# A change to a kernel

A Trainium2 kernel in raw Bass for eight cores. Each change is traced through the code before it is run; then its result is given, and at the end why.

## The inputs

From the reference program:

~~~python
kernel_name = 'mk_prb_d1_jaxref_r4_0fa56d'
~~~

The reference program's inputs, by name, type and shape, before any split over the cores:

~~~text
L0_attn_hidden_states: float32 [1, 2048, 512]
L0_attn_Wq: float32 [512, 512]
L0_attn_Wk: float32 [512, 512]
L0_attn_Wv: float32 [512, 512]
L0_attn_Wo: float32 [512, 512]
L0_attn_Wg1: float32 [16, 512]
L0_attn_Wg2: float32 [512, 16]
L0_attn_o_norm_weight: float32 [16]
L0_ffn_A: float32 [8, 64, 512]
L0_ffn_B: float32 [8, 512, 64]
L0_ffn_Wr: float32 [8, 512]
L0_ffn_br: float32 [8]
~~~

## The kernel

This version passes the check below. Parts that the changes do not touch are left out, as marked.

~~~python
from contextlib import ExitStack
import numpy as np
import concourse.bass as bass
from concourse import mybir
CORES = 8
P = 128
S = 2048
D = 512
NH = 32
HD = 16
HH = HD // 2
CH = 64
NCH = S // CH
# ... lines 14 to 16 left out
KT = D // P
ST = S // P
BW = 512
NB = S // BW
NQ = S // CORES
QT = NQ // P
VW = HD + 1
NPART = 3
SLOTS = 6
KR = SLOTS * HD
PART_ROWS = ((0, 3 * HD), (3 * HD, 5 * HD), (5 * HD, 6 * HD))
RING = 4
HB = 4
NHB = NH // HB
# ... lines 31 to 41 stand in the diff
AX = mybir.AxisListType
Q_AT = {"C": 0, "D": CH, "B": 2 * CH, "A": 3 * CH}
KEYS = {"A": (192, 512), "B": (128, 1024), "C": (64, 1536), "D": (0, 2048)}
RUN0 = [("B", i) for i in range(2)] + [("C", i) for i in range(3)]
RUN1 = [("A", 0)] + [("D", i) for i in range(4)]
NP_ = len(RUN0)
assert all(KEYS[q][1] == BW * sum(1 for r in RUN0 + RUN1 if r[0] == q) for q in "ABCD")
# ... lines 49 to 58 left out
GROUPS = [[[1, 2], [3, 4]], [[5, 0, 9], [6, 7, 10]], [[8, 11, 12, 13], [14, 15]]]
NG = len(GROUPS)
# ... lines 61 to 77 left out
TURN_BANK = 6
# ... lines 79 to 92 left out
def unit_width(u):
    return BW if UNITS[u][0] else NQ
# ... lines 95 to 97 left out
def merge_after(h):
    if h in (NH - HB, NH):
        return h // HB - 1
    if HB < h < NH - HB and h % HB == 2:
        return h // HB - 1
    return None
assert [merge_after(_h) for _h in range(NH + 1) if merge_after(_h) is not None] == list(range(NHB))
def gates_at(h):
    bt = (h + 7) // HB
    return bt if (h + 7) % HB == 0 and 2 <= bt < NHB else None
S1_USES = []
for _h in range(NH):
    for _n in range(NP_):
        if _n == 2 and _h >= 2 and gates_at(_h - 2) is not None:
            S1_USES.append(("gates", gates_at(_h - 2)))
        S1_USES.append((_h, _n))
def s1_at(h, n):
    return S1_USES.index((h, n))
MISC_USES = [("low rank", 0), ("km turned", 0), ("km ordered", 0), ("logits", 0), ("km turned", 1), ("km ordered", 1), ("gates", 0), ("gates", 1), ("masks", 0),
             ("max", 0)]
for _h in range(NH + 1):
    if 1 <= _h + 1 < NH:
        MISC_USES.append(("max", _h + 1))
    if merge_after(_h) is not None:
# ... lines 122 to 124 left out
def masks_at(h):
    return misc_at("masks", 0) if h < HB else misc_at("max", h - 2)
def rows_of(h):
    return (h, h + 2) if h and HB <= h + 2 < NH else (h,)
def build(nc, x, xt, xq, wqkv, wlr, wg2, wo, wa, wb, onorm, br, rope, ropeq, krows, cbias, fut, perm, identf, identb, tri,
          own, pick, sel, means, out):
    q_parts = nc.dram_tensor("q_parts", (NPART, NH, HD, NQ), BF16, kind="Internal").ap()
    k_parts = nc.dram_tensor("k_parts", (NPART, NH, HD, S), BF16, kind="Internal").ap()
    m_parts = nc.dram_tensor("m_parts", (NH, HD, NPART, NCH), BF16, kind="Internal").ap()
# ... lines 134 to 136 left out
    with ExitStack() as ctx:
        def sb(name, shape, dt):
            return ctx.enter_context(nc.sbuf_tensor(name, shape, dt))
        def sem(name):
            return ctx.enter_context(nc.semaphore(name))
        ps = ctx.enter_context(nc.psum_tensor("ps", [P, 8, BW], F32))
# ... lines 143 to 145 left out
        def carve(stage, words):
            at = place[stage]
            place[stage] = at + words
            assert place[stage] <= ARENA, (stage, place)
            return arena[:, at:at + words]
        xh = sb("xh", [P, 2, KT, BW], F32R)
        xl = sb("xl", [P, 2, KT, BW], F32R)
        wh = sb("wh", [P, 2, KT, D], F32R)
        wl = sb("wl", [P, 2, KT, D], F32R)
        xnq = sb("xnq", [P, KT, NQ], F32)
        idf = sb("idf", [P, P], F32)
# ... lines 157 to 162 left out
        lr = sb("lr", [P, NQ], F32)
# ... lines 164 to 166 left out
        qstack = sb("qstack", [P, NH, NQ], BF16)
        mstack = sb("mstack", [P, NH, NCH], BF16)
        maskq = sb("maskq", [P, NH, QT, NCH], BF16)
        raw = vall[:, 0:2 * KT * D].rearrange("p (w k n) -> p w k n", w=2, k=KT)
        tokens = qstack[:].rearrange("p h c -> p (h c)").bitcast(F32).rearrange("p (s t d) -> p s t d", s=2, d=D)
        x_sb, xt_sb = tokens[:, 0], tokens[:, 1]
        early = vall[:, 2 * KT * D:4 * KT * D].rearrange("p (s t d) -> p s t d", s=2, d=D)
# ... lines 174 to 178 left out
        wq_sb = carve("A", KT * D).rearrange("p (k n) -> p k n", k=KT)
# ... lines 180 to 183 left out
        csq = carve("A", 2 * NQ).rearrange("p (k c) -> p k c", k=2)
# ... lines 185 to 196 left out
        wg2_sb = carve("A", D)
# ... lines 198 to 205 left out
        stage = carve("B", 2 * HB * NQ).rearrange("p (s c) -> p s c", s=2 * HB)
        sq_first = carve("B", KT * NQ)
        hw = sq_first.rearrange("p (t n) -> p t n", t=QT)
        assert place["B"] == KT * D + 4 * 2 * BW
        sig = carve("B", KT * NQ).rearrange("p (k c) -> p k c", k=KT)
        merged = carve("B", 2 * NQ).rearrange("p (s c) -> p s c", s=2)
        GW = NCH + TOPK
        gate = carve("B", HB * QT * GW).rearrange("p (h t c) -> p h t c", h=HB, t=QT)
        ghit = carve("B", HB * QT * GW).rearrange("p (h t c) -> p h t c", h=HB, t=QT)
        top8 = carve("B", HB * QT * 8).rearrange("p (h t c) -> p h t c", h=HB, t=QT)
# ... lines 216 to 218 left out
        means_sb = carve("B", 2 * 32).rearrange("p (s k) -> p s k", s=2)
        onorm_sb = carve("B", 2)
        scratch = carve("B", 1)
        norm = carve("B", QT * NH).rearrange("p (t n) -> p t n", t=QT)
        wo_sb = carve("B", KT * D).rearrange("p (k n) -> p k n", k=KT)
        xres = carve("B", QT * D).rearrange("p (t d) -> p t d", t=QT)
        u_sb = carve("B", KT * NQ).rearrange("p (k c) -> p k c", k=KT)
        assert place["B"] >= 8704 + 2 * NPART * BW
        wb_sb = carve("B", KT * D).rearrange("p (k n) -> p k n", k=KT)
        esum = carve("B", QT * D).rearrange("p (t d) -> p t d", t=QT)
        hm = stage[:, 0:KT, :]
        late = qstack[:].rearrange("p h c -> p (h c)").bitcast(F32)
# ... lines 231 to 237 stand in the diff
        woh, wol = wh[:, 1], wl[:, 1]
        zh, zl = xh[:, 1, :, 0:NQ], xl[:, 1, :, 0:NQ]
        ld_x = [sem(f"ld_x{i}") for i in range(NB)]
        ld_xt = [sem(f"ld_xt_{i}") for i in range(2)]
        ld_xt0 = [sem(f"ld_xt0_{i}") for i in range(KT)]
        mean_set = sem("mean_set")
        w_mean = sem("w_mean")
# ... lines 245 to 297 left out
        s1_read = sem("s1_read")
# ... lines 299 to 301 left out
        exp_done = sem("exp_done")
# ... lines 303 to 311 left out
        hm_done = sem("hm_done")
        g_done = sem("g_done")
        sig_done = sem("sig_done")
        e_done = sem("e_done")
        e_read = sem("e_read")
        res_ready = sem("res_ready")
        sq_done = sem("sq_done")
# ... lines 319 to 331 stand in the diff
        wo_high = sem("wo_high")
        wo_split = sem("wo_split")
        o_done = sem("o_done")
        o_read = sem("o_read")
        st_o = sem("st_o")
        def pbank(u, half):
            return ps[:, 2 + (2 * u + half) % 4, 0:unit_width(u)]
        S1 = [ps[:, b, :] for b in range(2)]
        def s2_pair(i):
            b = 2 + 2 * (i % 2)
            return ps[:, b:b + 2, :].rearrange("p b c -> p (b c)")
        PV = ps[:, 6, 0:NQ]
        MISC = ps[:, 7, :]
        MISCB = MISC.bitcast(BF16)
        block = ctx.enter_context(nc.Block())
        def lowest(ops, eng, v):
# ... lines 348 to 350 left out
            ops.tensor_tensor(parts[:, v % 4, :, 2, 0:wd], rot[:, v % 4, :, 0:wd], parts[:, v % 4, :, 1, 0:wd],
                              ALU.subtract).then_inc(lo_done, 1)
        def residual(ops, eng, v):
# ... lines 354 to 358 left out
            ops.tensor_tensor(rot[:, v % 4, :, 0:wd], rot[:, v % 4, :, 0:wd], parts[:, v % 4, :, 0, 0:wd],
                              ALU.subtract).then_inc(res_done, 1)
        def masked(ops, eng, bt):
            eng.wait_ge(tk_step, 3 * bt + 3)
            mq = maskq[:, HB * bt:HB * bt + HB, :, :]
            ops.tensor_scalar(mq, ghit[:, :, :, 0:NCH], HIT, MASK, ALU.is_lt, ALU.mult).then_inc(mk_step, 1)
            eng.wait_ge(mk_step, bt + 1)
            ops.tensor_tensor(mq, mq, fut_sb[:].unsqueeze(1).broadcast_to((P, HB, QT, NCH)), ALU.add).then_inc(mask_ready, 1)
        @block.sync
        def _(sp):
# ... lines 369 to 382 left out
            sp.dma_start(idf[:], identf).then_inc(ld_id, 16)
# ... lines 384 to 390 left out
            sp.dma_start(wg2_sb[0:HD, :], wg2).then_inc(ld_gate, 16)
# ... lines 392 to 401 left out
            def load_parts(dst, src, done):
                for a, (r0, r1) in enumerate(PART_ROWS):
                    n = (r1 - r0) // HD
                    sp.dma_start(dst[r0:r1], src[a].unsqueeze(1).broadcast_to((HD, n) + tuple(src.shape[2:]))).then_inc(done, 16)
# ... lines 406 to 430 left out
            def load_means(g):
                sp.wait_ge(st_km[g], 16)
                for a, (r0, r1) in enumerate(PART_ROWS):
                    n = (r1 - r0) // HD
# ... lines 435 to 437 left out
            def load_queries(g):
                for s, n in slot_uses(0, g):
                    sp.wait_ge(st_part[s], 32 * n)
                for r0, r1 in PART_ROWS:
                    n = (r1 - r0) // HD
# ... lines 443 to 454 left out
            sp.dma_start(kstack[KR:P, :, :], krows.unsqueeze(1).broadcast_to((NCH, RING, S))).then_inc(ld_rows, 16)
# ... lines 456 to 474 left out
            sp.dma_start(xres, xqr).then_inc(ld_res, 16)
            for dst, src in ((sel_sb, sel), (means_sb, means), (onorm_sb, onorm), (wo_sb, wo)):
                sp.dma_start(dst, src).then_inc(ld_b, 16)
            for h in range(NH - RING):
                sp.wait_ge(s2_done, NG * (h + 1))
                load_stack(h + RING)
            for t in range(QT):
                sp.wait_ge(o_read, t + 1)
                sp.dma_start(outr[:, t, :], osb[:, t, :]).then_inc(st_o, 16)
            sp.wait_ge(st_o, 16 * QT)
        @block.tensor
        def _(pe):
# ... lines 487 to 549 left out
            def v_tile(t):
                n, at = t // 4, t % 4 * P
# ... lines 552 to 575 left out
            def gate_products(dst, bt):
                for r in range(HB):
                    for t in range(QT):
                        h, at = HB * bt + r, (QT * r + t) * NCH
# ... lines 580 to 582 left out
            def first_gates(bt):
                misc_free("gates", bt)
                pe.wait_ge(ld_m[0], 96)
                gate_products(MISC, bt).then_inc(misc_done, 1)
            def gates(bt):
                i = s1_at("gates", bt)
                wait(pe, s1_read, i - 1)
# ... lines 590 to 593 left out
            def first_masks():
                pe.wait_ge(mask_ready, 1)
                misc_free("masks", 0)
                for h in range(HB):
                    for t in range(QT):
                        at = (QT * h + t) * P
                        mm = pe.transpose(MISCB[KR:P, at:at + P], maskq[:, h, t, :], idb[:], tile_position=(0, KR))
                mm.then_inc(misc_done, 1)
            def max_rows(h):
                heads = rows_of(h)
                pe.wait_ge(mask_ready, heads[-1] // HB + 1)
                pe.wait_ge(mx_ready, h + 1)
                misc_free("max", h)
                for n, i in enumerate(heads):
                    for t in range(QT):
                        at = (QT * n + t) * P
                        mm = pe.transpose(MISCB[KR:P, at:at + P], maskq[:, i, t, :], idb[:], tile_position=(0, KR))
                mm.then_inc(misc_done, 1)
            def merge(bt):
                pe.wait_ge(pv_read, HB * (bt + 1))
# ... lines 614 to 618 left out
            def piece(h, n):
                i = s1_at(h, n)
                wait(pe, s1_read, i - 1)
# ... lines 622 to 626 left out
                for quad in range(4):
                    q, r = (RUN0, RUN1)[quad // 2][n]
                    at, o = 32 * quad, S1[i % 2][32 * quad:32 * quad + 32, :]
# ... lines 630 to 632 left out
                for quad in range(4):
                    at, o = 32 * quad, S1[i % 2][32 * quad:32 * quad + 32, :]
# ... lines 635 to 637 left out
            def scores(h, g):
                i = NG * h + g
                wait(pe, exp_done, i - 1)
# ... lines 641 to 652 left out
            def values(h, g):
                i = NG * h + g
                pe.wait_ge(exp_done, i + 1)
# ... lines 656 to 662 left out
            def turn_means(g):
                pe.wait_ge(ks_done, key_sums_before(UNITS.index((1, g, NB - 1)) + 1))
                misc_free("km turned", g)
                for i in range(2 * g, 2 * g + 2):
                    mm = pe.transpose(MISC[0:NCH, i * P:(i + 1) * P], ksum[:, i, :], idf[:])
                mm.then_inc(misc_done, 1)
            def order_means(g):
                misc_free("km ordered", g)
                for i in range(2 * g, 2 * g + 2):
                    mm = pe.matmul(MISC[:, i * NCH:(i + 1) * NCH], kmT[0:NCH, i * P:(i + 1) * P], perm_sb[0:NCH, :],
# ... lines 673 to 677 left out
            def gate_factor():
                pe.wait_ge(proj_read, NU)
                pe.wait_ge(ld_gate, 32)
                for j in range(KT):
                    pe.matmul(ps[:, 2 + j // 2, (j % 2) * NQ:(j % 2 + 1) * NQ], wg2_sb[0:HD, j * P:(j + 1) * P], lr[0:HD, :],
# ... lines 683 to 728 left out
            def expert(t):
# ... lines 730 to 732 left out
                for k in range(KT):
                    if t == 0:
                        pe.wait_ge(wa_split, k + 1)
                    for a, b in ((xnh, wah), (xnh, wal), (xnl, wah)):
                        mm = pe.matmul(ps[:, 2 + t, :], a[:, k, t * P:(t + 1) * P], b[:, k, :],
                                       start=(k == 0 and a is xnh and b is wah), stop=(k == KT - 1 and a is xnl))
                mm.then_inc(h_done, 1)
            def turn_hidden(t):
                pe.wait_ge(hw_done, t + 1)
                for j in range(KT):
                    mm = pe.transpose(ps[:, 4 + t, j * P:(j + 1) * P], hw[:, t, j * P:(j + 1) * P], idf[:])
                mm.then_inc(ht_done, 1)
            def expert_output(t, k):
# ... lines 746 to 748 left out
                mm = pe.matmul(ps[:, 4 + t, :], hm[:, k, t * P:(t + 1) * P], wb_sb[:, k, :], start=(k == 0), stop=(k == KT - 1))
# ... lines 750 to 766 left out
            expert_output(0, 3)
            max_rows(0)
            piece(1, 1)
            expert_output(1, 0)
            piece(1, 2)
            expert_output(1, 1)
            piece(1, 3)
# ... lines 774 to 810 stand in the diff
                if h + 2 < NH:
                    piece(h + 2, 0)
                if h >= 1:
                    values(h - 1, 1)
                if h + 2 < NH:
# ... lines 816 to 821 stand in the diff
                    scores(h, 1)
                    scores(h, 2)
                if h + 2 < NH:
                    piece(h + 2, 2)
                if h + 1 < NH:
# ... lines 827 to 837 stand in the diff
                    piece(h + 2, 4)
                if merge_after(h) is not None:
# ... lines 840 to 853 stand in the diff
                act.wait_ge(ln_step, 3 * n + 3)
                nc.scalar.activation(rstd[:, n, :], rstd[:, n, :], ACT.Sqrt).then_inc(ln_sqrt, 1)
            def token_high(b, k):
                if b == 0:
                    act.wait_ge(ld_xt0[k], 16)
                else:
                    act.wait_ge(ld_xt[b % 2], 16 * ((b + 1) // 2))
                if b > 1 and k == 0:
                    act.wait_ge(v_done, 4 * (b - 1))
                nc.scalar.copy(xh[:, b % 2, k, :], xt_of(b)[:, k, :]).then_inc(xh_done, 1)
            def weight_high(k):
                act.wait_ge(w_centred, k + 1)
                nc.scalar.copy(wh[:, 0, k, :], raw[:, 0, k, :]).then_inc(wh_done, 1)
            def query_rows():
                act.wait_ge(tp_done, 1)
                turned = ps[:, TURN_BANK:TURN_BANK + 2, :].rearrange("p b (k c) -> p (b k) c", c=NQ)
                nc.scalar.copy(xnq[:, :, 0:CH], turned[:, :, CH:2 * CH])
                nc.scalar.copy(xnq[:, :, CH:2 * CH], turned[:, :, 0:CH])
                nc.scalar.copy(xnq[:, :, 2 * CH:NQ], turned[:, :, 2 * CH:NQ]).then_inc(xnq_ready, 1)
            def v_copy(t):
# ... lines 874 to 878 left out
                nc.scalar.activation(v4[:, :, t, 0:HD], ps[:, V_BANKS[t % len(V_BANKS)], :].rearrange("p (h d) -> p h d", h=NH),
                                     ACT.Copy, scale=rstd[:, t // 4, t % 4:t % 4 + 1]).then_inc(v_read, 1)
            def high(u):
# ... lines 882 to 885 left out
                nc.scalar.copy(parts[:, u % 4, :, 0, 0:wd], rot[:, u % 4, :, 0:wd]).then_inc(hi_done, 1)
            def middle(u):
                wd = unit_width(u)
                act.wait_ge(res_done, u + 1)
                nc.scalar.copy(parts[:, u % 4, :, 1, 0:wd], rot[:, u % 4, :, 0:wd]).then_inc(mid_done, 1)
            act.wait_ge(mean_set, 1)
            nc.scalar.activation(mv[:, 0, 0:1], mean_sb[:, 0:1], ACT.Sqrt).then_inc(sqrt_loaded, 1)
# ... lines 893 to 896 left out
            for i in range(2):
                act.wait_ge(w_centred, KT + i + 1)
                nc.scalar.copy(wh[:, 1, 2 * i:2 * i + 2, :].rearrange("p k n -> p (k n)"),
# ... lines 900 to 932 left out
            nc.scalar.copy(lr[0:24, :], MISC[0:24, 0:NQ]).then_inc(misc_read, 1)
            def turned_means(g):
                act.wait_ge(misc_done, misc_at("km turned", g) + 1)
                nc.scalar.copy(kmT[0:NCH, 2 * g * P:(2 * g + 2) * P], MISC[0:NCH, 2 * g * P:(2 * g + 2) * P]).then_inc(misc_read, 1)
# ... lines 937 to 948 left out
            nc.scalar.copy(xnh, xnq[:]).then_inc(xn_high, 1)
            v_copy(10)
            v_copy(11)
            nc.scalar.copy(wah, wa_sb).then_inc(wa_high, 1)
            act.wait_ge(rt_step, 3)
            nc.scalar.activation(lexp, lexp, ACT.Exp).then_inc(rt_exp, 1)
            for i in range(2):
                act.wait_ge(g_done, 2 * i + 2)
                nc.scalar.activation(sig[:, 2 * i:2 * i + 2, :].rearrange("p k c -> p (k c)"), ps[:, 2 + i, :],
# ... lines 958 to 960 left out
            def first_mask_rows():
                act.wait_ge(misc_done, misc_at("masks", 0) + 1)
                nc.scalar.copy(qstack[KR:P, 0:HB, :].rearrange("p h c -> p (h c)"), MISCB[KR:P, :]).then_inc(misc_read, 1)
            def max_rows(h):
                act.wait_ge(misc_done, misc_at("max", h) + 1)
                heads = rows_of(h)
                nc.scalar.copy(qstack[KR:P, h:heads[-1] + 1:2, :],
                               MISCB[KR:P, 0:NQ * len(heads)].rearrange("p (h c) -> p h c", c=NQ)).then_inc(misc_read, 1)
            def hidden(i):
                act.wait_ge(ht_done, i + 1)
                nc.scalar.copy(hm[:, :, i * P:(i + 1) * P], ps[:, 4 + i, :].rearrange("p (k c) -> p k c", k=KT)).then_inc(hm_done, 1)
            def expert_sums(t):
                act.wait_ge(e_done, t + 1)
                nc.scalar.copy(esum[:, t, :], ps[:, 4 + t, :]).then_inc(e_read, 1)
            first_mask_rows()
            act.wait_ge(b_init, 1)
            nc.scalar.activation(scratch, idf[:, 0:1], ACT.Exp)
# ... lines 978 to 982 left out
            def exponential(h, g):
                i = NG * h + g
                act.wait_ge(s2_done, i + 1)
                wait(act, pv_done, i - PROBS + 1)
                nc.scalar.activation(prob[:, i % PROBS, 0:WIDTH[g]], s2_pair(i)[:, 0:WIDTH[g]], ACT.Exp,
                                     scale=float(HD) ** -0.5).then_inc(exp_done, 1)
            def evacuate(h):
                act.wait_ge(pv_done, NG * (h + 1))
                if h >= 2 * HB:
                    act.wait_ge(misc_done, misc_at("merge", h // HB - 2) + 1)
                nc.scalar.copy(stage[:, h % (2 * HB), :], PV).then_inc(pv_read, 1)
# ... lines 994 to 1007 stand in the diff
                if h and merge_after(h - 1) is not None:
                    merged_rows(merge_after(h - 1))
# ... lines 1010 to 1016 stand in the diff
                    max_rows(h + 1)
# ... lines 1018 to 1033 stand in the diff
                dve.wait_ge(w_mean, 1)
                nc.vector.tensor_tensor(raw[:, 0, k, :], raw[:, 0, k, :], ps[:, W_MEAN[0], :], ALU.subtract).then_inc(w_centred, 1)
            def centre_pair(i):
                dve.wait_ge(w_mean, 2)
                nc.vector.tensor_tensor(raw[:, 1, 2 * i:2 * i + 2, :], raw[:, 1, 2 * i:2 * i + 2, :],
                                        ps[:, W_MEAN[1], :].unsqueeze(1).broadcast_to((P, 2, D)), ALU.subtract).then_inc(w_centred, 1)
            def statistics(n):
                dve.wait_ge(ld_x[n], 16)
                for t in range(4):
                    cp = nc.vector.bn_stats(stats[:, t, :], x_of(n)[:, t, :])
                cp.then_inc(ln_step, 1)
                dve.wait_ge(ln_step, 3 * n + 1)
                for t in range(4):
                    cp = nc.vector.bn_aggr(mv[:, t, :], stats[:, t, :])
                cp.then_inc(ln_step, 1)
                dve.wait_ge(ln_step, 3 * n + 2)
                nc.vector.tensor_scalar(rstd[:, n, :], mv[:, :, 1], LN_EPS, None, ALU.add).then_inc(ln_step, 1)
            def inverse_deviations(n):
                dve.wait_ge(ln_sqrt, n + 1)
                nc.vector.reciprocal(rstd[:, n, :], rstd[:, n, :]).then_inc(ln_inv, 1)
            def normalise_queries():
                dve.wait_ge(ln_inv, 1)
                for t in range(QT):
                    cp = nc.vector.tensor_scalar(x_sb[:, t, :], x_sb[:, t, :], mv[:, t, 0:1], rstd[:, 0, t:t + 1],
                                                 ALU.subtract, ALU.mult)
                cp.then_inc(xq_ready, 1)
            def fold(n):
                dve.wait_ge(ld_rope[n % 2], 16 * (n // 2 + 1))
                dve.wait_ge(spread_done, n + 1)
                nc.vector.tensor_tensor(cs[:, n % 2], cs[:, n % 2], ps[:, ROW_BANK, :].unsqueeze(1).broadcast_to((P, 2, BW)),
                                        ALU.mult).then_inc(folded, 1)
            def route():
# ... lines 1066 to 1069 left out
                nc.vector.tensor_tensor(
                    lg[:, :, 0:NE], MISC[:, 0:48].rearrange("p (t r) -> p t r", t=QT)[:, :, 16:16 + NE],
                    br_sb.unsqueeze(1).broadcast_to((P, QT, NE)), ALU.add).then_inc(misc_read, 1)
# ... lines 1073 to 1075 left out
                for t in range(QT):
                    cp = nc.vector.match_replace(lghit[:, t, :], lmax8[:, t, :], lg[:, t, :], HIT)
                cp.then_inc(rt_step, 1)
                nc.vector.tensor_tensor(lexp, lg[:, :, 0:NE], lmax8[:, :, 0:1].broadcast_to((P, QT, NE)),
                                        ALU.subtract).then_inc(rt_step, 1)
            def route_weight():
                dve.wait_ge(rt_exp, 1)
                nc.vector.tensor_reduce(lsum, lexp, AX.X, ALU.add).then_inc(rt_step, 1)
                dve.wait_ge(rt_step, 4)
                nc.vector.tensor_scalar(lsum, lsum, float(RANK), None, ALU.mult).then_inc(rt_step, 1)
                dve.wait_ge(rt_step, 5)
                nc.vector.reciprocal(lsum, lsum).then_inc(rt_step, 1)
                dve.wait_ge(rt_step, 6)
                nc.vector.scalar_tensor_tensor(out=ew[:], in0=lghit[:, :, 0:NE], scalar=HIT,
                                               in1=lsum.unsqueeze(2).broadcast_to((P, QT, NE)),
                                               op0=ALU.is_equal, op1=ALU.mult).then_inc(rt_step, 1)
            def weight_low(k):
                dve.wait_ge(wh_done, k + 1)
                nc.vector.tensor_tensor(wl[:, 0, k, :], raw[:, 0, k, :], wh[:, 0, k, :].bitcast(F32), ALU.subtract).then_inc(wl_done, 1)
            def token_low(b, k):
                n = KT * b + k
                dve.wait_ge(xh_done, n + 1)
                nc.vector.tensor_tensor(xl[:, b % 2, k, :], xt_of(b)[:, k, :], xh[:, b % 2, k, :].bitcast(F32),
                                        ALU.subtract).then_inc(x_split, 1)
            def rotate(u):
# ... lines 1101 to 1112 left out
                nc.vector.tensor_tensor(pr[:, 0], lo, cos, ALU.mult)
                nc.vector.tensor_tensor(pr[:, 1], hi, sin, ALU.mult)
                nc.vector.tensor_tensor(pr[:, 2], lo, sin, ALU.mult)
                nc.vector.tensor_tensor(pr[:, 3], hi, cos, ALU.mult).then_inc(proj_read, 1)
            def key_sums(v):
                w, g, n = UNITS[v]
                dve.wait_ge(rot_done, v + 1)
                nc.vector.tensor_reduce(ksum[:, 2 * g:2 * g + 2, 8 * n:8 * n + 8],
                                        rot[:, v % 4].rearrange("p a (c k) -> p a c k", k=CH), AX.X,
                                        ALU.add).then_inc(ks_done, 1)
            nc.vector.memset(mean_sb, 1.0 / D).then_inc(mean_set, 1)
# ... lines 1124 to 1166 left out
            def split_means(g):
                at = misc_at("km ordered", g)
                dve.wait_ge(misc_done, at + 1)
                here = slice(2 * g, 2 * g + 2)
                sums = MISC[:, 2 * g * NCH:(2 * g + 2) * NCH].rearrange("p (i c) -> p i c", i=2)
                nc.vector.tensor_scalar(kmp[:, here, 0, :], sums, 1.0 / CH, None, ALU.mult).then_inc(km_step, 1)
                dve.wait_ge(km_step, 4 * g + 1)
                nc.vector.scalar_tensor_tensor(out=kmean[:, here, :], in0=sums, scalar=1.0 / CH, in1=kmp[:, here, 0, :],
                                               op0=ALU.mult, op1=ALU.subtract).then_inc(km_step, 1)
                nc.vector.scalar_tensor_tensor(out=kmp[:, here, 1, :], in0=sums, scalar=1.0 / CH, in1=kmp[:, here, 0, :],
                                               op0=ALU.mult, op1=ALU.subtract).then_inc(misc_read, 1)
                dve.wait_ge(km_step, 4 * g + 2)
                dve.wait_ge(misc_read, at + 1)
                nc.vector.tensor_tensor(kmp[:, here, 2, :], kmean[:, here, :], kmp[:, here, 1, :], ALU.subtract).then_inc(km_step, 2)
# ... lines 1181 to 1189 left out
            nc.vector.tensor_tensor(xnl, xnq[:], xnh.bitcast(F32), ALU.subtract).then_inc(xn_split, 1)
            nc.vector.memset(gate[:, :, :, NCH:GW], SENT)
            dve.wait_ge(ld_const, 16 * 6)
            def biased(bt):
                if bt < 2:
                    i, done, read, src = misc_at("gates", bt), misc_done, misc_read, MISC
                else:
                    i, done, read = s1_at("gates", bt), s1_done, s1_read
# ... lines 1198 to 1200 left out
                nc.vector.tensor_tensor(gate[:, :, :, 0:NCH], src[:, 0:HB * QT * NCH].rearrange("p (h t c) -> p h t c", h=HB, t=QT),
                                        cbias_sb[:].unsqueeze(1).broadcast_to((P, HB, QT, NCH)), ALU.add).then_inc(read, 1)
            def largest(bt, r):
                if r == 0 and bt < 2:
                    dve.wait_ge(misc_read, misc_at("gates", bt) + 1)
                elif r == 0:
                    dve.wait_ge(s1_read, s1_at("gates", bt) + 1)
                for t in range(QT):
                    cp = nc.vector.max(top8[:, r, t, :], gate[:, r, t, 0:NCH])
                if r == HB - 1:
                    cp.then_inc(tk_step, 1)
            def chosen(bt, r):
# ... lines 1213 to 1217 left out
                for t in range(QT):
                    cp = nc.vector.match_replace(ghit[:, r, t, :], top8[:, r, t, :], gate[:, r, t, :], HIT)
                if r == HB - 1:
                    cp.then_inc(tk_step, 1)
            def piece(h, n):
                i = s1_at(h, n)
                dve.wait_ge(s1_done, i + 1)
                nc.vector.tensor_reduce(mxp[:, h % 2, n:n + 1], S1[i % 2], AX.X, ALU.max).then_inc(s1_read, 1)
            def maxima_own(h):
                dve.wait_ge(s1_read, s1_at(h, NP_ - 1) + 1)
                nc.vector.tensor_tensor(mxs, mxp[:, h % 2, :].unsqueeze(1).broadcast_to((P, QT, NP_)), pick_sb[:],
                                        ALU.add).then_inc(mx_step, 1)
# ... lines 1230 to 1233 left out
            def weigh(t):
                dve.wait_ge(h_done, t + 1)
                dve.wait_ge(rt_step, 7)
                nc.vector.tensor_tensor(hw[:, t, :].rearrange("p (e r) -> p e r", e=NE),
                                        ps[:, 2 + t, :].rearrange("p (e r) -> p e r", e=NE),
                                        ew[:, t, :].unsqueeze(2).broadcast_to((P, NE, RANK)), ALU.mult).then_inc(hw_done, 1)
            for bt in range(2):
                biased(bt)
                for r in range(HB):
                    largest(bt, r)
                for r in range(HB):
# ... lines 1245 to 1248 left out
            dve.sem_inc(b_init, 1)
            weigh(0)
            weigh(1)
            for n in range(NP_):
                piece(0, n)
            maxima_own(0)
            piece(1, 0)
# ... lines 1256 to 1273 stand in the diff
                nc.vector.tensor_copy(stage[:, h % (2 * HB), :], PV).then_inc(pv_read, 1)
            for h in range(NH + 1):
                if h + 2 < NH:
                    piece(h + 2, 0)
                if h + 1 < NH:
                    maxima_own(h + 1)
                if h + 2 < NH:
# ... lines 1281 to 1283 left out
                bt, step = (h + 7) // HB, (h + 7) % HB
                gating = 2 <= bt < NHB
                if gating and step == 0:
                    biased(bt)
                if gating:
                    for r in range(2 * (step % 2), 2 * (step % 2) + HB // 2):
                        if step < 2:
                            largest(bt, r)
                        else:
                            chosen(bt, r)
                for n in range(2, NP_):
                    if h + 2 < NH:
                        piece(h + 2, n)
# ... lines 1297 to 1322 stand in the diff
                pool.wait_ge(wh_done, KT + i + 1)
                nc.gpsimd.tensor_tensor(wl[:, 1, 2 * i:2 * i + 2, :].rearrange("p k n -> p (k n)"),
                                        raw[:, 1, 2 * i:2 * i + 2, :].rearrange("p k n -> p (k n)"),
                                        wh[:, 1, 2 * i:2 * i + 2, :].rearrange("p k n -> p (k n)").bitcast(F32),
                                        ALU.subtract).then_inc(wlv_done, 1)
            pool.wait_ge(wlv_done, 2)
            pool.wait_ge(wl_done, KT)
            pool.wait_ge(x_split, 2 * KT)
            pool.wait_ge(ln_step, 3 + 1)
            nc.gpsimd.memset(v4[:, :, :, HD:VW], 1.0).then_inc(ones_set, 1)
            def rotation_sums(u):
# ... lines 1334 to 1337 left out
                nc.gpsimd.tensor_tensor(rot[:, u % 4, 0, 0:wd], pr[:, 0], pr[:, 1], ALU.subtract)
                nc.gpsimd.tensor_tensor(rot[:, u % 4, 1, 0:wd], pr[:, 2], pr[:, 3], ALU.add).then_inc(rot_done, 1)
# ... lines 1340 to 1364 left out
            for k in range(KT):
                nc.gpsimd.tensor_tensor(wal[:, k, :], wa_sb[:, k, :], wah[:, k, :].bitcast(F32), ALU.subtract).then_inc(wa_split, 1)
# ... lines 1367 to 1370 left out
            nc.gpsimd.tensor_tensor(xres, xres, esum, ALU.add).then_inc(res_ready, 1)
            def gated(bt):
# ... lines 1373 to 1377 left out
                nc.gpsimd.tensor_tensor(merged[:, e, :], merged[:, e, :], onorm_sb[:, e:e + 1].broadcast_to((P, NQ)),
                                        ALU.mult).then_inc(u_step, 1)
                pool.wait_ge(u_step, bt + j + 1)
                if e == 0:
                    nc.gpsimd.tensor_tensor(u_sb[:, j, :], merged[:, e, :], sig[:, j, :], ALU.mult).then_inc(u_done, 1)
                else:
                    nc.gpsimd.tensor_tensor(merged[:, e, :], merged[:, e, :], sig[:, j, :], ALU.mult).then_inc(u_step, 1)
                    pool.wait_ge(u_step, bt + j + 2)
                    nc.gpsimd.tensor_tensor(u_sb[:, j, :], u_sb[:, j, :], merged[:, e, :], ALU.add).then_inc(u_done, 1)
            for bt in range(2, NHB):
                masked(nc.gpsimd, pool, bt)
                if bt >= 3:
                    gated(bt - 3)
                if bt == 2:
                    pool.wait_ge(ld_b, 16 * 4)
                    pool.wait_ge(v_done, ST)
# ... lines 1394 to 1401 stand in the diff
    import concourse.bacc as bacc
    from concourse.bass_utils import run_bass_kernel_spmd
    bf = ml_dtypes.bfloat16
    def tiled(w):
        return np.ascontiguousarray(w.reshape(KT, P, -1).transpose(1, 0, 2))
    x = np.asarray(L0_attn_hidden_states).reshape(NCH, CH, D)
    halves = np.arange(D).reshape(2, 16, 2, HH).transpose(0, 2, 1, 3).reshape(-1)
# ... lines 1409 to 1411 left out
    inv = (np.float32(1.0) / np.float32(10000.0) ** (np.arange(0, HD, 2, dtype=np.float32) / np.float32(HD))).astype(np.float32)
    after = np.arange(CH)[None, :] > np.arange(CH)[:, None]
    tri = np.tile(np.where(after, MASK, 0.0), (2, 1)).astype(bf)
    full, none, late = np.full((CH, CH), MASK), np.zeros((CH, CH)), np.where(after.T, MASK, 0.0)
    own = np.stack([np.block([[full, late], [late, none]]),
                    np.block([[late, full], [none, late]])], axis=1).astype(bf)
# ... lines 1418 to 1426 left out
    for e in range(2):
        for r in range(4):
            sel[32 * r:32 * r + HD, e, HD * e:HD * e + HD] = np.eye(HD)
            sel[32 * r + HD, e, HD - HD * e:2 * HD - HD * e] = 1.0
            means[32 * r + HD * e:32 * r + HD * e + HD, e, 2 * r + e] = 1.0 / HD
            means[32 * r + HD - HD * e, e, 2 * r + e] = RMS_EPS
            onorm[32 * r + HD * e:32 * r + HD * e + HD, e] = np.asarray(L0_attn_o_norm_weight).reshape(HD)
    rows = np.arange(D).reshape(KT, 2, HB, HD).transpose(0, 2, 1, 3).reshape(-1)
    shared = {
        "wqkv": wqkv, "wlr": wlr, "wg2": np.ascontiguousarray(np.asarray(L0_attn_Wg2).T[:, rows]),
        "wo": tiled(np.asarray(L0_attn_Wo).T[rows]), "wa": tiled(np.asarray(L0_ffn_A).reshape(NE * RANK, D).T),
        "wb": tiled(np.asarray(L0_ffn_B).transpose(0, 2, 1).reshape(NE * RANK, D)),
# ... lines 1439 to 1447 left out
    for c in range(CORES):
# ... lines 1449 to 1458 left out
        maps.append({
            "x": np.ascontiguousarray(x[keys].reshape(S, D)), "xt": tiled(x[keys].reshape(S, D).T), "xq": np.ascontiguousarray(x[mine].reshape(NQ, D)),
# ... lines 1461 to 1468 left out
    out = nc.dram_tensor("out", (NQ, D), F32, kind="ExternalOutput").ap()
    build(nc, *args, out)
    r = run_bass_kernel_spmd(nc, maps, core_ids=list(range(CORES)))
    y = np.empty((NCH, CH, D), np.float32)
    for c in range(CORES):
        y[queries[c]] = r.results[c]["out"].reshape(QT * 2, CH, D)
    return y.reshape(1, S, D)
~~~

## The check

Each version is built for the chip and then run in the instruction-level simulator with its race detector on. The run must end, and the outputs must be finite and agree with the reference within bounds. A version can fail by a data race, a semaphore race, a deadlock, NaN or inf, wrong values, a read of memory that it has not written, or a refusal by the build. The simulator fills memory that was never written with NaN and refuses most reads of bytes that still belong to an earlier tile. The race detector takes semaphore waits and drains, with what follows from them, as order. Queue order serves between TensorE's matmuls and transposes, except in the row-tile case below; on another engine it does not order a compute instruction's write after an earlier compute instruction's read, whatever the distance. It also counts as data races, when nothing orders them, two engines on one PSUM bank and 32-partition quadrant, reads included; two matmuls from different row tiles of one tiling mode into one bank and quadrant; and two Pool instructions in which different Q7 cores both read or both write the same 16 partitions, the cores being counted from each operand's start partition. A wait on an engine's compute instruction covers its earlier compute instructions. Most reads of SBUF or PSUM bytes last written under another tensor's name are refused, padding included.

## Change 1, to the kernel above

~~~diff
--- before.py
+++ after.py
@@ -31,11 +31,13 @@
 NEG = -1e30
 MASK = -float(2 ** 46)
 SENT = 3.0e38
+RSQRT_GUESS = 0x5f3759df
 HIT = 2.0e38
 RMS_EPS = 1e-6
 LN_EPS = 1e-5
 F32 = mybir.dt.float32
 BF16 = mybir.dt.bfloat16
+I32 = mybir.dt.int32
 F32R = mybir.dt.float32r
 ALU = mybir.AluOpType
 ACT = mybir.ActivationFunctionType
@@ -231,7 +233,7 @@
         sq_at = [sq_first[:, NQ * i:NQ * (i + 1)] for i in range(NHB // 2)] + [late[:, NQ * i:NQ * (i + 1)] for i in range(NHB // 2)]
         z = late[:, KT * NQ:2 * KT * NQ].rearrange("p (k c) -> p k c", k=KT)
         wide = late[:, 3 * KT * NQ:3 * KT * NQ + QT * D].rearrange("p (t n) -> p t n", t=QT)
-        ms_sb = late[:, 2 * KT * NQ:2 * KT * NQ + NQ]
+        newton = late[:, 2 * KT * NQ:2 * KT * NQ + 3 * QT * NH].rearrange("p (s t n) -> p s t n", s=3, t=QT)
         osb = late[:, 2 * KT * NQ:2 * KT * NQ + QT * D].rearrange("p (t d) -> p t d", t=QT)
         wah, wal = xh[:, 0], xl[:, 0]
         xnh, xnl = wh[:, 0, :, 0:NQ], wl[:, 0, :, 0:NQ]
@@ -319,13 +321,14 @@
         u_step = sem("u_step")
         u_done = sem("u_done")
         ms_done = sem("ms_done")
-        ms_read = sem("ms_read")
-        ms_turned = sem("ms_turned")
-        sqrt_done = sem("sqrt_done")
+        root_done = sem("root_done")
+        root_step = sem("root_step")
         sqrt_loaded = sem("sqrt_loaded")
-        norm_step = sem("norm_step")
         norm_done = sem("norm_done")
         wide_done = sem("wide_done")
+        last_step = sem("last_step")
+        last_high = sem("last_high")
+        last_split = sem("last_split")
         z_done = sem("z_done")
         z_high = sem("z_high")
         z_split = sem("z_split")
@@ -774,37 +777,47 @@
             expert_output(1, 2)
             piece(1, 4)
             expert_output(1, 3)
-            def mean_squares(batches):
-                pe.wait_ge(sq_done, max(batches) + 1)
-                for bt in batches:
-                    r = 32 * (bt // 2)
-                    mm = pe.matmul(ps[r:r + 32, 1, 0:NQ], means_sb[:, bt % 2, :], sq_at[bt], start=(bt % 2 == 0),
-                                   stop=(bt % 2 == 1), tile_position=(0, r))
+            def wide_at(j):
+                b, at = ((0, 0), (0, NQ), (1, NQ), (3, 0))[j]
+                return ps[:, b, at:at + NQ]
+            def first_mean_squares():
+                pe.wait_ge(s1_read, len(S1_USES))
+                pe.wait_ge(sq_done, 2 * (KT - 1))
+                for t in range(QT):
+                    for j in range(KT - 1):
+                        for e in range(2):
+                            at = NH * t + 2 * HB * j
+                            mm = pe.matmul(ps[:, 1, at:at + 2 * HB], sq_at[2 * j + e][:, t * P:(t + 1) * P], means_sb[:, e, 0:2 * HB],
+                                           start=(e == 0), stop=(e == 1))
                 mm.then_inc(ms_done, 1)
-            def turn_squares(i):
-                pe.wait_ge(ms_read, i + 1)
-                rows = 32 * (KT - 1 + i)
+            def last_mean_squares():
+                pe.wait_ge(sq_done, NHB)
+                pe.wait_ge(exp_done, NG * NH - 1)
                 for t in range(QT):
-                    mm = pe.transpose(ps[:, i, NQ + t * P:NQ + t * P + rows], ms_sb[0:rows, t * P:(t + 1) * P],
-                                      idf[0:rows, 0:rows])
-                mm.then_inc(ms_turned, 1)
+                    for e in range(2):
+                        at = NH * t + 2 * HB * (KT - 1)
+                        mm = pe.matmul(ps[:, 2, at:at + 2 * HB], sq_at[NHB - 2 + e][:, t * P:(t + 1) * P], means_sb[:, e, 0:2 * HB],
+                                       start=(e == 0), stop=(e == 1))
+                mm.then_inc(ms_done, 1)
             def widen(j):
                 pe.wait_ge(norm_done, 1 if j < KT - 1 else 2)
-                if j == 2:
-                    pe.wait_ge(exp_done, NG * NH)
                 for t in range(QT):
-                    mm = pe.matmul(ps[:, 2 + j, t * P:(t + 1) * P],
-                                   wide[:, t, P * j:P * j + P], idf[:], start=True, stop=True)
+                    mm = pe.transpose(wide_at(j)[:, t * P:(t + 1) * P],
+                                      wide[:, t, P * j:P * j + P], idf[:])
                 mm.then_inc(wide_done, 1)
-            def output(j):
-                pe.wait_ge(wo_split, 1)
-                pe.wait_ge(z_split, j + 1)
-                for t in range(QT):
-                    for a, b in ((zh, woh), (zh, wol), (zl, woh)):
-                        mm = pe.matmul(ps[:, 6 * t, :], a[:, j, t * P:(t + 1) * P], b[:, j, :], start=(j == 0 and a is zh and b is woh),
-                                       stop=(j == KT - 1 and a is zl))
-                    if j == KT - 1:
-                        mm.then_inc(o_done, 1)
+            def output(j, t):
+                if j == 0:
+                    pe.wait_ge(wo_split, 1)
+                    pe.wait_ge(z_done, KT - 1)
+                if j < KT - 1:
+                    pe.wait_ge(z_split, j + 1)
+                else:
+                    pe.wait_ge(last_split, 1)
+                for a, b in ((zh, woh), (zh, wol), (zl, woh)):
+                    mm = pe.matmul(ps[:, t, :], a[:, j, t * P:(t + 1) * P], b[:, j, :], start=(j == 0 and a is zh and b is woh),
+                                   stop=(j == KT - 1 and a is zl))
+                if j == KT - 1:
+                    mm.then_inc(o_done, 1)
             for h in range(NH + 1):
                 if h < NH:
                     scores(h, 0)
@@ -816,6 +829,10 @@
                     piece(h + 2, 1)
                 if h >= 1:
                     values(h - 1, 2)
+                if h == NH - 2:
+                    first_mean_squares()
+                if h == NH:
+                    output(0, 0)
                 if gates_at(h) is not None:
                     gates(gates_at(h))
                 if h < NH:
@@ -827,11 +844,9 @@
                     max_rows(h + 1)
                 if h + 2 < NH:
                     piece(h + 2, 3)
-                if h == NH - 2:
-                    pe.wait_ge(s1_read, len(S1_USES))
-                    mean_squares([0, 2, 4, 6, 1, 3, 5])
                 if h == NH - 1:
-                    turn_squares(0)
+                    for j in range(KT - 1):
+                        widen(j)
                 if h < NH:
                     values(h, 0)
                 if h + 2 < NH:
@@ -840,14 +855,14 @@
                     merge(merge_after(h))
                 if h == HB - 1:
                     pe.wait_ge(ld_b, 16 * 4)
-            mean_squares([NHB - 1])
-            for j in range(KT - 1):
-                widen(j)
-            turn_squares(1)
-            output(0)
+            output(0, 1)
+            last_mean_squares()
+            output(1, 0)
             widen(KT - 1)
-            for j in range(1, KT):
-                output(j)
+            output(1, 1)
+            for j in range(2, KT):
+                for t in range(QT):
+                    output(j, t)
         @block.scalar
         def _(act):
             def deviations(n):
@@ -994,14 +1009,15 @@
             def merged_rows(bt):
                 act.wait_ge(misc_done, misc_at("merge", bt) + 1)
                 nc.scalar.activation(sq_at[bt], MISC[:, 0:NQ], ACT.Square).then_inc(sq_done, 1)
+                if bt == NHB - 1:
+                    return
                 wait(act, u_done, bt - 1)
                 nc.scalar.copy(merged[:, bt % 2, :], MISC[:, 0:NQ]).then_inc(misc_read, 1)
-            def roots(i):
-                act.wait_ge(ms_turned, i + 1)
-                quarters = slice(0, KT - 1) if i == 0 else slice(KT - 1, KT)
-                turned = ps[:, i, NQ:2 * NQ].rearrange("p (t j n) -> p t j n", t=QT, n=32)
-                nc.scalar.activation(norm.rearrange("p t (j n) -> p t j n", j=KT)[:, :, quarters, :],
-                                     turned[:, :, quarters, 0:2 * HB], ACT.Sqrt).then_inc(sqrt_done, 1)
+            def last_roots():
+                act.wait_ge(ms_done, 2)
+                at = slice(2 * HB * (KT - 1), NH)
+                nc.scalar.activation(norm[:, :, at], ps[:, 2, 0:QT * NH].rearrange("p (t n) -> p t n", t=QT)[:, :, at],
+                                     ACT.Sqrt).then_inc(root_done, 1)
             for h in range(NH + 1):
                 if h < NH:
                     exponential(h, 0)
@@ -1010,7 +1026,7 @@
                 if 1 <= h < NH - 2:
                     evacuate(h - 1)
                 if h == NH:
-                    roots(0)
+                    nc.scalar.activation(scratch, idf[:, 0:1], ACT.Sqrt)
                 if h < NH:
                     exponential(h, 1)
                 if h + 1 < NH:
@@ -1018,16 +1034,9 @@
                 if h < NH:
                     exponential(h, 2)
             merged_rows(NHB - 1)
-            def output_high(j):
-                act.wait_ge(z_done, j + 1)
-                nc.scalar.copy(zh[:, j, :], z[:, j, :]).then_inc(z_high, 1)
-            act.wait_ge(ms_done, 2)
-            nc.scalar.copy(ms_sb[32 * (KT - 1):P, :], ps[32 * (KT - 1):P, 1, 0:NQ]).then_inc(ms_read, 1)
-            output_high(0)
-            roots(1)
-            output_high(1)
-            output_high(2)
-            output_high(3)
+            last_roots()
+            act.wait_ge(z_done, KT)
+            nc.scalar.copy(zh[:, KT - 1, :], z[:, KT - 1, :]).then_inc(last_high, 1)
         @block.vector
         def _(dve):
             def centre(k):
@@ -1256,18 +1265,52 @@
             maxima(0)
             for n in range(1, NP_):
                 piece(1, n)
-            def inverse(i):
-                dve.wait_ge(sqrt_done, i + 1)
-                at = slice(0, 8 * (KT - 1)) if i == 0 else slice(8 * (KT - 1), NH)
-                nc.vector.reciprocal(norm[:, :, at], norm[:, :, at]).then_inc(norm_step, 1)
-                dve.wait_ge(norm_step, i + 1)
+            def wide_at(j):
+                b, at = ((0, 0), (0, NQ), (1, NQ), (3, 0))[j]
+                return ps[:, b, at:at + NQ]
+            def spread_heads(part, y, at):
                 n = at.stop - at.start
-                nc.vector.tensor_copy(wide[:, :, HD * at.start:HD * at.stop].rearrange("p t (n d) -> p t n d", d=HD),
-                                      norm[:, :, at].unsqueeze(3).broadcast_to((P, QT, n, HD))).then_inc(norm_done, 1)
+                for t in range(QT):
+                    cp = nc.vector.scalar_tensor_tensor(out=wide[:, t, HD * at.start:HD * at.stop].rearrange("p (n d) -> p n d", d=HD),
+                                                        in0=part[:, t].unsqueeze(2).broadcast_to((P, n, HD)), scalar=1.5,
+                                                        in1=y[:, t].unsqueeze(2).broadcast_to((P, n, HD)), op0=ALU.add, op1=ALU.mult)
+                cp.then_inc(norm_done, 1)
+            def inverse_roots():
+                here = slice(0, 2 * HB * (KT - 1))
+                x, minus_half, y = newton[:, 0, :, here], newton[:, 1, :, here], norm[:, :, here]
+                sq = newton[:, 2, :, here]
+                mean = ps[:, 1, 0:QT * NH].rearrange("p (t n) -> p t n", t=QT)[:, :, here]
+                dve.wait_ge(ms_done, 1)
+                nc.vector.tensor_copy(x, mean)
+                nc.vector.tensor_scalar(minus_half, mean, -0.5, None, ALU.mult).then_inc(root_step, 1)
+                dve.wait_ge(root_step, 1)
+                nc.vector.tensor_scalar(sq.bitcast(I32), x.bitcast(I32), 1, None, ALU.logical_shift_right).then_inc(root_step, 1)
+                dve.wait_ge(root_step, 2)
+                nc.vector.tensor_scalar(y.bitcast(I32), sq.bitcast(I32), -1, RSQRT_GUESS, ALU.mult, ALU.add).then_inc(root_step, 1)
+                for i in range(3):
+                    dve.wait_ge(root_step, 3 * i + 3)
+                    nc.vector.tensor_tensor(sq, y, y, ALU.mult).then_inc(root_step, 1)
+                    dve.wait_ge(root_step, 3 * i + 4)
+                    nc.vector.tensor_tensor(sq, sq, minus_half, ALU.mult).then_inc(root_step, 1)
+                    dve.wait_ge(root_step, 3 * i + 5)
+                    if i < 2:
+                        nc.vector.scalar_tensor_tensor(out=y, in0=sq, scalar=1.5, in1=y, op0=ALU.add, op1=ALU.mult).then_inc(root_step, 1)
+                    else:
+                        spread_heads(sq, y, here)
             def normed(j):
-                dve.wait_ge(wide_done, j + 1)
-                dve.wait_ge(u_done, 2 * j + 2)
-                nc.vector.tensor_tensor(z[:, j, :], ps[:, 2 + j, 0:NQ], u_sb[:, j, :], ALU.mult).then_inc(z_done, 1)
+                dve.wait_ge(wide_done, max(j + 1, 2))
+                if j < KT - 1:
+                    dve.wait_ge(u_done, 2 * j + 2)
+                else:
+                    dve.wait_ge(last_step, 2)
+                nc.vector.tensor_tensor(z[:, j, :], wide_at(j), u_sb[:, j, :], ALU.mult).then_inc(z_done, 1)
+            def gate_last():
+                dve.wait_ge(sq_done, NHB)
+                dve.wait_ge(u_done, NHB - 1)
+                nc.vector.scalar_tensor_tensor(out=merged[:, 1, :], in0=MISC[:, 0:NQ], scalar=onorm_sb[:, 1:2], in1=sig[:, KT - 1, :],
+                                               op0=ALU.mult, op1=ALU.mult).then_inc(last_step, 1)
+                dve.wait_ge(last_step, 1)
+                nc.vector.tensor_tensor(u_sb[:, KT - 1, :], u_sb[:, KT - 1, :], merged[:, 1, :], ALU.add).then_inc(last_step, 1)
             def evacuate(h):
                 dve.wait_ge(pv_done, NG * (h + 1))
                 dve.wait_ge(misc_done, misc_at("merge", h // HB - 2) + 1)
@@ -1297,26 +1340,25 @@
                 if NH - 2 <= h < NH:
                     evacuate(h - 1)
                 if h == NH - 2:
-                    dve.wait_ge(ms_done, 1)
-                    nc.vector.tensor_copy(ms_sb[0:32 * (KT - 1), :], ps[0:32 * (KT - 1), 1, 0:NQ]).then_inc(ms_read, 1)
+                    inverse_roots()
+                if h == NH - 1:
+                    for j in range(KT - 1):
+                        normed(j)
             evacuate(NH - 1)
-            def output_low(j):
-                dve.wait_ge(z_high, j + 1)
-                nc.vector.tensor_tensor(zl[:, j, :], z[:, j, :], zh[:, j, :].bitcast(F32), ALU.subtract).then_inc(z_split, 1)
-            inverse(0)
-            normed(0)
-            normed(1)
-            output_low(0)
-            inverse(1)
-            normed(2)
-            output_low(1)
-            normed(3)
-            output_low(2)
-            output_low(3)
+            gate_last()
+            dve.wait_ge(root_done, 1)
+            at = slice(2 * HB * (KT - 1), NH)
+            nc.vector.reciprocal(norm[:, :, at], norm[:, :, at]).then_inc(last_step, 1)
+            dve.wait_ge(last_step, 3)
+            nc.vector.tensor_copy(wide[:, :, P * (KT - 1):].rearrange("p t (n d) -> p t n d", d=HD),
+                                  norm[:, :, at].unsqueeze(3).broadcast_to((P, QT, 2 * HB, HD))).then_inc(norm_done, 1)
+            normed(KT - 1)
+            dve.wait_ge(last_high, 1)
+            nc.vector.tensor_tensor(zl[:, KT - 1, :], z[:, KT - 1, :], zh[:, KT - 1, :].bitcast(F32), ALU.subtract).then_inc(last_split, 1)
             dve.wait_ge(res_ready, 1)
             for t in range(QT):
                 dve.wait_ge(o_done, t + 1)
-                nc.vector.tensor_tensor(osb[:, t, :], ps[:, 6 * t, :], xres[:, t, :], ALU.add).then_inc(o_read, 1)
+                nc.vector.tensor_tensor(osb[:, t, :], ps[:, t, :], xres[:, t, :], ALU.add).then_inc(o_read, 1)
         @block.gpsimd
         def _(pool):
             for i in range(2):
@@ -1394,8 +1436,15 @@
                     nc.gpsimd.tensor_copy(woh, wo_sb).then_inc(wo_high, 1)
                     pool.wait_ge(wo_high, 1)
                     nc.gpsimd.tensor_tensor(wol, wo_sb, woh.bitcast(F32), ALU.subtract).then_inc(wo_split, 1)
-            for bt in range(NHB - 3, NHB):
+            def split_quarter(j):
+                pool.wait_ge(z_done, j + 1)
+                nc.gpsimd.tensor_copy(zh[:, j, :], z[:, j, :]).then_inc(z_high, 1)
+                pool.wait_ge(z_high, j + 1)
+                nc.gpsimd.tensor_tensor(zl[:, j, :], z[:, j, :], zh[:, j, :].bitcast(F32), ALU.subtract).then_inc(z_split, 1)
+            for bt in range(NHB - 3, NHB - 1):
                 gated(bt)
+            for j in range(KT - 1):
+                split_quarter(j)
 def kernel(L0_attn_hidden_states, L0_attn_Wq, L0_attn_Wk, L0_attn_Wv, L0_attn_Wo, L0_attn_Wg1, L0_attn_Wg2,
            L0_attn_o_norm_weight, L0_ffn_A, L0_ffn_B, L0_ffn_Wr, L0_ffn_br):
     import ml_dtypes
~~~

### Trace

1. The hunks in order:
 - Constants `RSQRT_GUESS` and `I32` are added.
 - `ms_sb` is dropped and `newton` takes `late` words 2048 to 2239.
 - Semaphores `ms_read`, `ms_turned`, `sqrt_done`, `norm_step` go; `root_done`, `root_step`, `last_step`, `last_high`, `last_split` come.
 - PE: `first_mean_squares` uses bank 1, `last_mean_squares` bank 2, `widen` banks 0, 0, 1, 3, `output(j, t)` banks 0 and 1. Their places in the head loop move to h = 30, 31 and 32.
 - ACT: `merged_rows(7)` returns early, `last_roots` replaces `roots`, a Sqrt preload is added at h = 32, and only the last quarter of `zh` remains.
 - DVE: `inverse_roots` runs at h = 30, `normed(0..2)` at h = 31, then `gate_last`, the last reciprocal, spread, `normed(3)` and the last `zl`.
 - Pool: `gated` stops at batch 6 and `split_quarter` covers three quarters.

2. The Newton arithmetic. `root_step` is 1 after `minus_half`, 2 after the shift, 3 after the guess. Trip i=0 waits 3, 4, 5 and brings it to 6; trip 1 waits 6, 7, 8 and brings it to 9; trip 2 waits 9, 10, 11 and then spreads. The unsignalled copy into `x` is covered by the wait for 1, since that increment is on a later DVE instruction. The guess is an fp32 computation on integers near 1.6e9, off by some hundred units out of 2^23 per binade. Three steps of y(1.5 - 0.5xy²) absorb that. The shift is a raw-bit operation, exact. Each DVE instruction has at most one PSUM tensor input. The values are sound.

3. PSUM banks. Does `first_mean_squares` meet a DVE read of bank 1? `pe.wait_ge(s1_read, len(S1_USES))` says every S1 use has been read. DVE reads bank 1 after `ms_done` 1, and `widen(0)` waits `norm_done` 1, which follows both mean reads. `normed` waits `max(j + 1, 2)`, so bank 0 is read only after both of its widenings; `widen(2)` is on bank 1, read at `wide_done` 3. `output(0, 0)` waits `z_done` 3, after those reads. `last_mean_squares` waits `exp_done` 95, so exponential index 94, pair banks 2 and 3, has finished; index 95 is on banks 4 and 5. `widen(3)` on bank 3 falls under the same wait. Each two-matmul group closes before the next `start` in its bank, so clearing the bits of the whole bank, as the Trainium skill's PSUM page has it, loses nothing.

4. Semaphore progress. `first_mean_squares` needs `sq_done` 6, batches 0 to 5. Batch 5 merges at h = 26, before h = 30. `normed(2)` needs `u_done` 6, and `gated(5)` is in the Pool tail before `split_quarter`. `gated(6)` needs the batch 6 merge, made at h = 28. `gate_last` needs `u_done` 7 and `sq_done` 8; the last merge is issued at PE h = 32 after `output(0, 0)`, which needs only `wo_split` and quarter 0. `last_step` goes 1, 2, 3, matching the waits. No cycle is seen.

5. The moved writes into `late`. `late` is `qstack` seen as fp32: NH*NQ = 8192 bf16, so 4096 words, with head h at words 128h to 128h+127. `newton` at 2048 to 2239 lies over heads 16 and 17, finished long before h = 30. `z` at 1024 to 2047 lies over heads 8 to 15, also finished.

6. `wide = late[:, 3 * KT * NQ:...]` begins at word 3072 and holds two rows of 512. `spread_heads` with `here = slice(0, 24)` writes columns 0 to 383 of each row:
 - t = 0: words 3072 to 3455, which are heads 24, 25 and 26;
 - t = 1: words 3584 to 3967, which are heads 28, 29 and 30.
 Head 31 is words 3968 to 4095, untouched by this first spread. Head 30 is words 3840 to 3967, exactly the end of the t = 1 write. Formerly all of `wide` was written after `evacuate(NH - 1)`, with every score finished.

7. Is head 30 still being read? PE at h = 30 issues `scores(30, 0)`, `values(29, 1)`, `values(29, 2)`, `first_mean_squares()`, then under `if h < NH:` `scores(h, 1)` and `scores(h, 2)`. Scores for groups 1 and 2 of head 30 therefore come after the `ms_done` increment. The body of `scores` is partly left out. The printed `nc.scalar.copy(qstack[KR:P, h:heads[-1] + 1:2, :], ...)` puts each head's mask rows into `qstack` beside its queries and against the `krows` in `kstack`, and the score matmuls are the reason for those rows. Each key group needs the head's queries and masks, so both later calls read `qstack[:, 30, :]`.

8. Does a DVE wait cover them? At h = 30 DVE runs `evacuate(29)`, with `pv_done` at NG*30 = 90, met by `values(29, 2)`. It then waits `ms_done` 1, and after that only `root_step`, which DVE increments itself. None follows `scores(30, 1)` or `scores(30, 2)`. In the other direction, `scores(30, 1)` has i = 91 and waits `exp_done` 90; `scores(30, 2)` waits 91. Those are ACT's and say nothing of the DVE spread. The write of words 3840 to 3967 and the PE reads are unordered.

9. Could program distance save it? The spread comes after a dozen short DVE instructions, so the reads may well finish first in time and the numbers may be right. Nothing signals that, however, and the detector counts waits rather than elapsed time. The finding stands as a race.

10. The remaining places. The last spread, words 3456 to 3583 and 3968 to 4095 (heads 27 and 31), waits `root_done`, which follows `ms_done` 2, placed on PE after every score. `osb` over `newton` is written after `o_done`. `merged[:, 1, :]` in `gate_last` waits `u_done` 7, past Pool's last read of it, and `u_sb[:, 3]` is complete from `gated(6)`. `gate_last` reads bank 7 after ACT's square, and ACT makes no later read there. These close.

11. Weighing. Arithmetic, banks and semaphore counts hold. The one fault is the first spread into `wide`, whose t = 1 row covers head 30 of `qstack` while `scores(30, 1)` and `scores(30, 2)` are still unordered with it. The forecast is a data race in SBUF between DVE's write and TensorE's read, reported at h = 30 before any output is compared.

Verdict before the run: it fails with a data race (chance of passing: 8 in 100).

### Result

The version failed with a data race.

~~~text
RaceCondition: Single-core race (core 0)
WRITE(qstack) without proper synchronization with prior op READ(qstack) which is PE instruction #2658, but this WRITE is only synchronized with PE instructions through #2657.
Prior Instruction I-3690 :  PE Matmult wait:S[exp_done]>=90 out=[dt.float32@ps_set+2048:[[4096, 128], [1, 256]]] in=[dt.bfloat16@qstack_set+7680:[[8192, 128], [1, 256]], dt.bfloat16@kstack_set+4736:[[8192, 128], [1, 128]]] start_tensor_calc=True stop_tensor_calc=True tile_size=(128, 128) tile_position=(0, 0) 
Current Instruction I-5431 : DVE TensorScalarPtr out=[dt.float32@qstack_set+3584:[[4096, 128], [1, 384]]] in=[dt.float32@qstack_set+2208:[[4096, 128], [1, 24], [0, 16]], 1.5, dt.float32@arena_set+8503:[[15750, 128], [1, 24], [0, 16]]] op0=AluOpType.add reverse0=False op1=AluOpType.mult reverse1=False apply_transpose=False is_tensor_scalar_addr=False is_scalar_tensor_tensor=True is_tensor_tensor_scan=False negate_second_output=False  update:S[norm_done]++1
~~~

## Trying a fix

Steps 6 to 8 found this: the DVE write at word 3584 is the t = 1 row, and PE #2658, reading `qstack` at 7680 after `exp_done` 90, is `scores(30, 1)`. The repair must order `scores(30, 2)` too; `s2_done` at 93 covers both.

~~~diff
--- before.py
+++ after.py
@@ -1297,4 +1297,5 @@
                         nc.vector.scalar_tensor_tensor(out=y, in0=sq, scalar=1.5, in1=y, op0=ALU.add, op1=ALU.mult).then_inc(root_step, 1)
                     else:
+                        dve.wait_ge(s2_done, NG * (NH - 1))
                         spread_heads(sq, y, here)
             def normed(j):
~~~

Head 30's last score group raises `s2_done` to 93, so every read of words up to 3967 precedes the spread; head 31 stays outside it. The new risk is a cycle. `scores(30, 2)` needs `exp_done` 91, which likely rests only on DVE work before `inverse_roots`, and `widen(0)` is issued after those scores. The later path from `normed` to `output` has not run yet, so a hidden fault or wrong values remain possible. Chance of passing: 86 in 100.

The patched version passed the check.

The run confirms that waiting for `s2_done` at 93 ends the race and that nothing later in the check fails; the patched version was not run on a chip. It cures the fault and keeps the early spread. It gives up the overlap of the spread with the last two score groups of head 30. The t = 0 half, on heads 24 to 26, needed no such wait, so the wait could stand before the t = 1 instruction alone. The forecast's "likely" rested on left-out lines.

## Why change 1 failed

The deciding rule, from the check and the message, is that a write must be ordered after another engine's earlier read of the same bytes by a semaphore wait or drain, or by what follows from one. Before the change `wide` had the same address, but its spread followed `evacuate(NH - 1)`, which waits for `pv_done` 96, after every score.

The architecture page of the Trainium skill calls unsynchronised access by two engines to the same memory a real hazard, so a chip could be harmed; whether its timing would show it was not tried.

The trace in hindsight. Steps 6 to 8 decided it: the word ranges, the place of `ms_done`, and the lack of a later wait. The message names one of the two score groups; the other is issued after it with no wait on DVE that covers it, so it is equally unordered.

Step 4 is false where it says `output(0, 0)` "needs only `wo_split` and quarter 0". With j = 0 it also runs `pe.wait_ge(z_done, KT - 1)`, a wait for 3, as step 3 states. No cycle results.

Step 7 rested on the left-out body of `scores`; the read of `qstack` printed in the message settles that for `scores(30, 1)`. For `scores(30, 2)` it remains an inference from the same function.

No second fault appeared. The patched version passes, which supports the bank, count and Newton checks of steps 2 to 4 in the simulator.

To carry over. When a write into a buffer that reuses another's space is moved earlier, work out in one unit which parts of the other buffer it covers, and check that the last read of each by another engine is ordered before the write, by a wait that the writer has passed or by what follows from one.
